# A change to a kernel

A Trainium2 kernel in Tile for eight cores. Each change is traced through the code before it is run; then its result is given, and at the end why.

## The inputs

From the reference program:

~~~python
kernel_name = 'mk_seq_postln_d1_jaxref_r8_1ad984'
~~~

The reference program's inputs, by name, type and shape, before any split over the cores:

~~~text
L0_attn_x: bfloat16 [8, 512, 256]
L0_attn_Wq: bfloat16 [256, 256]
L0_attn_Wk: bfloat16 [64, 256]
L0_attn_Wv: bfloat16 [64, 256]
L0_attn_Wo: bfloat16 [256, 256]
L0_ffn_w_gate: bfloat16 [256, 1024]
L0_ffn_w_up: bfloat16 [256, 1024]
L0_ffn_w_down: bfloat16 [1024, 256]
~~~

## The kernel

This version passes the check below.

~~~python
import numpy as np
import ml_dtypes
import concourse.bass as bass
import concourse.tile as tile
from concourse import mybir
BF = mybir.dt.bfloat16
F32 = mybir.dt.float32
A = mybir.AluOpType
F = mybir.ActivationFunctionType
SCALE = 8.0 ** -0.5
EPS = 1e-5
S, D, H, G = 512, 256, 32, 8
SETS = [(0, 0), (0, 1), (0, 2), (1, 0), (1, 1), (1, 2), (2, 0), (2, 1)]
BLOCKS = [(0, 128), (128, 128), (256, 128), (384, 64), (448, 64)]
def input_shard_spec():
    return {"L0_attn_x": (("core_a", "core_b", "hbm"), None, None)}
def _consts():
    ident = np.eye(128, dtype=np.float32)
    pq = np.zeros((128, 256), np.float32)
    for i in range(3):
        for r in range(4):
            for d in range(8):
                rho, col = 32 * i + 8 * r + d, 32 * r + 8 * i + d
                pq[rho, col] = 1.0
                e, sgn = (d - 4, 1.0) if d >= 4 else (d + 4, -1.0)
                pq[32 * i + 8 * r + e, 128 + col] = sgn
    pkv = np.zeros((128, 192), np.float32)
    for g in range(G):
        for d in range(8):
            c = 8 * g + d
            pkv[c, c] = 1.0
            e, sgn = (d - 4, 1.0) if d >= 4 else (d + 4, -1.0)
            pkv[8 * g + e, 64 + c] = sgn
            pkv[64 + c, 128 + c] = 1.0
    sel = np.zeros((128, 8, 128), np.float32)
    ones = np.zeros((128, 24), np.float32)
    par_of = (np.arange(128) // 32) % 2
    ones[:, 16] = par_of == 0
    ones[:, 17] = par_of == 1
    for s, (t, i) in enumerate(SETS):
        for r in range(4):
            for d in range(8):
                sel[8 * s + d, s, 32 * r + 8 * i + d] = 1.0
                sel[64 + 8 * s + d, s, 32 * r + 8 * i + d] = 1.0
            ones[32 * r + 24 + i, 2 * s + r % 2] = 1.0
            ones[32 * r + 27 + i, 2 * s + r % 2] = 1.0
    inv = 1.0 / 10000.0 ** (np.arange(0, 8, 2, dtype=np.float32) / 8)
    fr = np.einsum("i,j->ij", np.arange(S, dtype=np.float32), inv.astype(np.float32))
    emb = np.concatenate([fr, fr], -1)
    cos = np.tile(np.cos(emb).T, (16, 1))
    sin = np.tile(np.sin(emb).T, (16, 1))
    kcs = np.concatenate([cos[:64], sin[64:]], 0)
    return ident, pq, pkv, ones, cos, sin, kcs, sel
def kernel(tc, ins, outs):
    nc = tc.nc
    out = outs[0]
    x = ins["L0_attn_x"]
    ident, pq, pkv, ones, cos, sin, kcs, sel = _consts()
    bf = ml_dtypes.bfloat16
    cat = lambda *ps: np.ascontiguousarray(np.concatenate(ps, 1))
    c_a = nc.inline_tensor(cat(ident, pkv).astype(bf), name="c_a")
    c_b = nc.inline_tensor(cat(kcs).astype(bf), name="c_b")
    c_c = nc.inline_tensor(cat(pq, cos[:, :128], sin[:, :128], sel[:, 0, :]).astype(bf), name="c_c")
    c_d = nc.inline_tensor(cat(cos[:, 128:], sin[:, 128:]).astype(bf), name="c_d")
    c_e = nc.inline_tensor(np.ascontiguousarray(sel[:, 1:].reshape(128, 896)).astype(bf), name="c_e")
    c_f = nc.inline_tensor(np.ascontiguousarray(ones), name="c_f")
    import contextlib
    with contextlib.ExitStack() as es:
        cp = es.enter_context(tc.tile_pool(name="const", bufs=1))
        wp = es.enter_context(tc.tile_pool(name="work", bufs=2))
        pp = es.enter_context(tc.tile_pool(name="probs", bufs=4))
        psS = es.enter_context(tc.tile_pool(name="psS", bufs=2, space=bass.MemoryType.PSUM))
        psM = es.enter_context(tc.tile_pool(name="psM", bufs=4, space=bass.MemoryType.PSUM))
        ms = contextlib.ExitStack()
        ms.enter_context(tc.manual_schedule(engines={mybir.EngineType.PE, mybir.EngineType.Activation, mybir.EngineType.DVE, mybir.EngineType.Pool}))
        ca = cp.tile([128, 320], BF, name="ca")
        kcst = cp.tile([128, S], BF, name="kcst")
        cc_ = cp.tile([128, 640], BF, name="cc_")
        trig = cp.tile([128, 2, 384], BF, name="trig")
        selt = cp.tile([128, 7, 128], BF, name="selt")
        onesf = cp.tile([128, 24], F32, name="onesf")
        xs = cp.tile([128, 4, D], BF, name="xs")
        wq = cp.tile([96, 3, D], BF, name="wq")
        wkv = cp.tile([128, D], BF, name="wkv")
        wo = cp.tile([128, 2, D], BF, name="wo")
        wg = cp.tile([128, 2, 1024], BF, name="wg")
        wu = cp.tile([128, 2, 1024], BF, name="wu")
        wd = cp.tile([128, 2, 4, D], BF, name="wd")
        xv = x[0, :, :].rearrange("(t p) d -> p t d", p=128)
        nc.scalar.dma_start(out=ca[:], in_=c_a[:, :])
        nc.sync.dma_start(out=wkv[:64, :], in_=ins["L0_attn_Wk"][:, :])
        nc.sync.dma_start(out=wkv[64:, :], in_=ins["L0_attn_Wv"][:, :])
        nc.scalar.dma_start(out=xs[:, 0:2, :], in_=xv[:, 0:2, :])
        nc.sync.dma_start(out=xs[:, 2:4, :], in_=xv[:, 2:4, :])
        nc.scalar.dma_start(out=kcst[:], in_=c_b[:, :])
        nc.sync.dma_start(out=wq[:, 0:2, :], in_=ins["L0_attn_Wq"][0:192, :].rearrange("(t p) d -> p t d", p=96))
        nc.sync.dma_start(out=cc_[:], in_=c_c[:, :])
        nc.sync.dma_start(out=onesf[:], in_=c_f[:, :])
        nc.sync.dma_start(out=wq[:64, 2, :], in_=ins["L0_attn_Wq"][192:256, :])
        nc.sync.dma_start(out=selt[:], in_=c_e[:, :].rearrange("p (a s) -> p a s", a=7))
        nc.sync.dma_start(out=trig[:], in_=c_d[:, :].rearrange("p (a s) -> p a s", a=2))
        nc.sync.dma_start(out=wo[:], in_=ins["L0_attn_Wo"][:, :].rearrange("(t p) d -> p t d", p=128))
        nc.sync.dma_start(out=wg[:], in_=ins["L0_ffn_w_gate"][:, :].rearrange("(t p) i -> p t i", p=128))
        nc.sync.dma_start(out=wu[:], in_=ins["L0_ffn_w_up"][:, :].rearrange("(t p) i -> p t i", p=128))
        nc.sync.dma_start(out=wd[:], in_=ins["L0_ffn_w_down"][:, :].rearrange("(h j r) n -> j h r n", h=2, r=4))
        idt = ca[:, 0:128]
        pkvt = ca[:, 128:320]
        pqt = cc_[:, 0:256]
        trig0 = cc_[:, 256:512].rearrange("p (a s) -> p a s", a=2)
        sel0 = cc_[:, 512:640]
        zero = cp.tile([128, 512], BF, name="zero")
        nc.vector.memset(zero[:], 0.0)
        mhalf = cp.tile([128, 1], F32, name="mhalf")
        nc.gpsimd.memset(mhalf[:], -0.5)
        id2 = cp.tile([128, 128], BF, name="id2")
        nc.gpsimd.tensor_scalar(id2[:], idt, 2.0, None, op0=A.mult)
        xT = cp.tile([128, 2, S], BF, name="xT")
        wqT = cp.tile([128, 3, 2, 256], BF, name="wqT")
        wkvT = cp.tile([128, 2, 192], BF, name="wkvT")
        woT = cp.tile([128, 2, D], BF, name="woT")
        QT = cp.tile([128, 3, S], BF, name="QT")
        KR = cp.tile([128, S], BF, name="KR")
        KF = cp.tile([128, 8, S], BF, name="KF")
        KP = [[cp.tile([128, S], BF, name="KP%d_%d" % (i, j)) for j in range(2)] for i in range(8)]
        V = cp.tile([128, 4, G, 9], BF, name="V")
        nc.gpsimd.memset(V[:, :, :, 8:9], 1.0)
        work = [0.0]
        def mm(o_, l_, r_, start, stop):
            nc.tensor.matmul(o_, l_, r_, start=start, stop=stop)
            n = 1
            for k in r_.shape[1:]:
                n *= k
            work[0] += n * l_.shape[0] / 128.0
        def tr(o_, i_, id_):
            nc.tensor.transpose(o_, i_, id_)
            work[0] += i_.shape[1] * i_.shape[0] / 128.0
        def warm(dst, n):
            nc.tensor.matmul(dst, zero[:, 0:128], zero[:, 0:n], start=True, stop=True)
            work[0] += n
        du = psM.tile([128, 512], F32, name="du", tag="om")
        for _ in range(6):
            warm(du[:], 512)
        pkw = psM.tile([128, 2, 192], F32, name="pkw", tag="om")
        for kt in range(2):
            mm(pkw[:, kt, :], wkv[:, kt * 128:(kt + 1) * 128], pkvt, True, True)
        nc.vector.tensor_copy(wkvT[:], pkw[:])
        pt = [psM.tile([128, 2, 256], BF, name="ptx", tag="om") for _ in range(2)]
        for hf in range(2):
            for tt in range(2):
                for kt in range(2):
                    tr(pt[hf][:, kt, tt * 128:(tt + 1) * 128], xs[:, 2 * hf + tt, kt * 128:(kt + 1) * 128], idt)
        nc.vector.tensor_copy(xT[:, :, 0:256], pt[0][:])
        nc.scalar.copy(xT[:, :, 256:512], pt[1][:])
        scA = psS.tile([128, 1024], F32, name="sc", tag="sc")
        scB = psS.tile([128, 1024], F32, name="sc", tag="sc")
        def wq_t(t, dst):
            n = 96 if t < 2 else 64
            for kt in range(2):
                mm(dst[:, kt * 256:(kt + 1) * 256], wq[:n, t, kt * 128:(kt + 1) * 128], pqt[:n, :], True, True)
        def q_mm(t, c0, cn, da, dr):
            for o_, lo in ((da, 0), (dr, 128)):
                for kt in range(2):
                    mm(o_, wqT[:, t, kt, lo:lo + 128], xT[:, kt, c0:c0 + cn], kt == 0, kt == 1)
        def q_rope(dst, pa, pr, shape, cos_, sin_):
            ta = wp.tile([128, 384], BF, name="ta")
            tb = wp.tile([128, 384], BF, name="tb")
            n = 1
            for k in shape:
                n *= k
            va, vb = ta[:, 0:n], tb[:, 0:n]
            if len(shape) == 2:
                va, vb = (v.rearrange("p (t q) -> p t q", t=shape[0]) for v in (va, vb))
            nc.vector.tensor_tensor(va, pa, cos_, op=A.mult)
            nc.vector.tensor_tensor(vb, pr, sin_, op=A.mult)
            nc.vector.tensor_tensor(dst, va, vb, op=A.add)
        pka = psM.tile([128, 512], F32, name="pka", tag="om")
        for hf in range(2):
            for kt in range(2):
                mm(pka[:, hf * 256:(hf + 1) * 256], wkvT[:, kt, 0:128], xT[:, kt, hf * 256:(hf + 1) * 256], kt == 0, kt == 1)
        for hf in range(2):
            cs = slice(hf * 256, (hf + 1) * 256)
            nc.vector.tensor_tensor(KR[:, cs], pka[:, cs], kcst[:, cs], op=A.mult)
        wq_t(0, scA[:, 0:512])
        nc.scalar.copy(wqT[:, 0].rearrange("p k c -> p (k c)"), scA[:, 0:512])
        wq_t(1, scA[:, 512:1024])
        nc.scalar.copy(wqT[:, 1].rearrange("p k c -> p (k c)"), scA[:, 512:1024])
        pk = psM.tile([128, 512], F32, name="pk", tag="om")
        mm(pk[:], sel0, KR[:], True, True)
        q_mm(0, 0, 128, scB[:, 0:128], scB[:, 128:256])
        wq_t(2, scB[:, 512:1024])
        nc.scalar.activation(KP[0][0][:], pk[:], F.Identity, scale=onesf[:, 16:17], bias=onesf[:, 0:1])
        q_rope(QT[:, 0, 0:128], scB[:, 0:128], scB[:, 128:256], (128,), trig0[:, 0, :], trig0[:, 1, :])
        nc.scalar.copy(wqT[:, 2].rearrange("p k c -> p (k c)"), scB[:, 512:1024])
        nc.vector.tensor_scalar(KP[0][1][:], pk[:], onesf[:, 17:18], onesf[:, 1:2], op0=A.mult, op1=A.add)
        def setup_rest():
            def kp_set(s, tag, engs):
                pk = psM.tile([128, 512], F32, name="pk", tag="om")
                mm(pk[:], selt[:, s - 1, :], KR[:], True, True)
                nc.vector.tensor_copy(KF[:, s, :], pk[:])
                for par in range(2):
                    engs[par].tensor_scalar(KP[s][par][:], KF[:, s, :], onesf[:, 16 + par:17 + par], onesf[:, 2 * s + par:2 * s + par + 1], op0=A.mult, op1=A.add)
            kp_set(1, "u", (nc.vector, nc.vector))
            pv = psM.tile([128, 4, 64], F32, name="pv", tag="om")
            for kt in range(4):
                for k2 in range(2):
                    mm(pv[:, kt, :], xT[:, k2, kt * 128:(kt + 1) * 128], wkvT[:, k2, 128:192], k2 == 0, k2 == 1)
            nc.vector.tensor_copy(V[:, :, :, 0:8], pv[:].rearrange("p k (g d) -> p k g d", g=G))
            yield
            kp_set(2, "om", (nc.vector, nc.gpsimd))
            yield
            kp_set(3, "om", (nc.gpsimd, nc.gpsimd))
            yield
            pa = psM.tile([128, 2, 128], F32, name="pa", tag="om")
            pr = psM.tile([128, 2, 128], F32, name="pr", tag="om")
            for t in (1, 2):
                q_mm(t, 0, 128, pa[:, t - 1, :], pr[:, t - 1, :])
            q_rope(QT[:, 1:3, 0:128], pa[:], pr[:], (2, 128), *(trig0[:, k:k + 1, :].to_broadcast([128, 2, 128]) for k in range(2)))
            yield
            tag = ["g", "u"]
            for step in (4, 5, "q0", 6, "q1", 7, "q2"):
                if isinstance(step, int):
                    kp_set(step, "om", (nc.gpsimd, nc.gpsimd))
                else:
                    t = int(step[1])
                    pa = psM.tile([128, 384], F32, name="pa", tag="om")
                    pr = psM.tile([128, 384], F32, name="pr", tag="om")
                    for o_, lo in ((pa, 0), (pr, 128)):
                        for kt in range(2):
                            mm(o_[:], wqT[:, t, kt, lo:lo + 128], xT[:, kt, 128:512], kt == 0, kt == 1)
                        if lo == 0:
                            yield
                    q_rope(QT[:, t, 128:512], pa[:], pr[:], (384,), trig[:, 0, :], trig[:, 1, :])
                yield
            woP = cp.tile([128, 2, 2, 128], BF, name="woP")
            for ot in range(2):
                nc.gpsimd.tensor_copy(woP[:, ot].rearrange("p j (h d) -> p j h d", d=8), wo[:, ot, :].rearrange("p (h j d) -> p j h d", j=2, d=8))
            yield
            pt = psM.tile([128, 2, D], BF, name="pto", tag="om")
            for kt in range(2):
                for ot in range(2):
                    tr(pt[:, kt, ot * 128:(ot + 1) * 128], woP[:, ot, kt, :], idt)
            nc.vector.tensor_copy(woT[:], pt[:])
        def scores_exp(b0, bn, heads, pad):
            sc = psS.tile([128, 1024], F32, name="sc", tag="sc")
            if pad > 0:
                warm(sc[:, 0:pad], pad)
            scv = sc[:].rearrange("p (b k j q) -> p b k j q", b=2, k=4, q=bn)
            for kt in range(4):
                for j in range(len(heads) // 2):
                    for b in range(2):
                        s, r = divmod(heads[j], 4)
                        p = 64 * b
                        mm(scv[:, b, kt, j, :], KP[s][r][p:p + 64, kt * 128:(kt + 1) * 128],
                           QT[p:p + 64, SETS[s][0], b0:b0 + bn], True, True)
            pr = pp.tile([128, 1024], BF, name="pr")
            nc.scalar.activation(pr[:], sc[:], F.Exp, scale=SCALE)
            return pr[:].rearrange("p (b k n) -> p b k n", b=2, k=4)
        def av(o, pr, heads, bn):
            for b in range(2):
                h = heads[0] + 2 * b
                for kt in range(4):
                    mm(o[:, h if bn == 128 else h // 2, :], pr[:, b, kt, :], V[:, kt, h // 4, :], kt == 0, kt == 3)
        def layernorm(dst, y, bn, eps):
            st = wp.tile([128, 6], F32, name="st")
            mv = wp.tile([128, 2], F32, name="mv")
            ve = wp.tile([128, 1], F32, name="ve")
            rs = wp.tile([128, 1], F32, name="rs")
            nc.vector.bn_stats(st[:bn, :], y)
            nc.vector.bn_aggr(mv[:bn, :], st[:bn, :])
            nc.vector.tensor_scalar(ve[:bn, :], mv[:bn, 1:2], eps, None, op0=A.add)
            nc.gpsimd.tensor_tensor(rs[:bn, :], ve[:bn, :], mhalf[:bn, :], op=A.pow)
            nc.vector.tensor_scalar(dst, y, mv[:bn, 0:1], rs[:bn, :], op0=A.subtract, op1=A.mult)
        ffn_done = [0]
        tail = [False]
        def post(bi, o):
            b0, bn = BLOCKS[bi]
            last = bi == len(BLOCKS) - 1
            def gap(n=1):
                for _ in range(n):
                    yield
            nh = H if bn == 128 else H // 2
            rd = wp.tile([128, H], F32, name="rd")
            on = wp.tile([128, 256], BF, name="on")
            nc.vector.reciprocal(rd[:, :nh], o[:, :, 8])
            if bn == 128:
                onv = on[:].rearrange("p (j h d) -> p h j d", j=2, d=8)
                ov = o[:].rearrange("p (h j) e -> p h j e", j=2)[:, :, :, 0:8]
                rv = rd[:].rearrange("p (h j) -> p h j", j=2).unsqueeze(3).to_broadcast([128, 16, 2, 8])
            else:
                onv = on[:, 0:128].rearrange("p (h d) -> p h d", d=8)
                ov = o[:, :, 0:8]
                rv = rd[:, :nh].unsqueeze(2).to_broadcast([128, nh, 8])
            nc.vector.tensor_tensor(onv, ov, rv, op=A.mult)
            yield from gap(3 if bn == 128 else 2)
            pt = psM.tile([128, 2, 128], BF, name="pt2", tag="om")
            if bn == 128:
                for j in range(2):
                    tr(pt[:, j, :], on[:, j * 128:(j + 1) * 128], idt)
            else:
                tr(pt[:, :, 0:64], on[:, 0:128], idt)
            oT = wp.tile([128, 2, 128], BF, name="oT")
            nc.vector.tensor_copy(oT[:, :, :bn], pt[:, :, :bn])
            yield from gap()
            pw = psM.tile([128, D], F32, name="pwo", tag="om")
            for kt in range(2):
                mm(pw[:bn, kt * 128:(kt + 1) * 128], xT[:, kt, b0:b0 + bn], idt, kt == 0, False)
            for kt in range(2):
                mm(pw[:bn, :], oT[:, kt, :bn], woT[:, kt, :], False, kt == 1)
            x1 = wp.tile([128, D], BF, name="x1", bufs=3)
            layernorm(x1[:bn, :], pw[:bn, :], bn, EPS)
            yield from gap(3)
            pt = psM.tile([128, 2, 128], BF, name="pt3", tag="om")
            for kt in range(2):
                tr(pt[:, kt, :bn], x1[:bn, kt * 128:(kt + 1) * 128], idt[:bn, :bn])
            x1T = wp.tile([128, 2, 128], BF, name="x1T")
            nc.vector.tensor_copy(x1T[:, :, :bn], pt[:, :, :bn])
            yield from gap()
            hs = []
            def up_half(pool_tile, w, hf, r0):
                for r in (r0, r0 + 1):
                    for kt in range(2):
                        mm(pool_tile[:, r, :bn], w[:, kt, bass.ds(hf * 512 + r, 128, step=4)], x1T[:, kt, :bn], kt == 0, kt == 1)
            while ffn_done[0] < bi:
                yield
            for hf in range(2):
                if last:
                    gu = psS.tile([128, 2, 4, 128], F32, name="gu", tag="sc")
                    pg, pu = gu[:, 0], gu[:, 1]
                else:
                    pg = psM.tile([128, 4, 128], F32, name="pg", tag="om")
                up_half(pg, wg, hf, 0)
                yield from gap()
                up_half(pg, wg, hf, 2)
                yield from gap()
                th = wp.tile([128, 4, 128], F32, name="th")
                silu = tail[0]
                if silu:
                    nc.scalar.activation(th[:, :, :bn], pg[:, :, :bn], F.Silu)
                else:
                    nc.scalar.activation(th[:, :, :bn], pg[:, :, :bn], F.Tanh, scale=0.5)
                if not last:
                    pu = psM.tile([128, 4, 128], F32, name="pu", tag="om")
                up_half(pu, wu, hf, 0)
                yield from gap()
                up_half(pu, wu, hf, 2)
                h = wp.tile([128, 4, 128], F32, name="h")
                a = wp.tile([128, 4, 128], F32, name="a")
                if silu:
                    nc.vector.scalar_tensor_tensor(h[:, :, :bn], th[:, :, :bn], 2.0, pu[:, :, :bn], op0=A.mult, op1=A.mult)
                    nc.scalar.activation(a[:, :, :bn], h[:, :, :bn], F.Abs)
                else:
                    g1 = wp.tile([128, 4, 128], F32, name="g1")
                    nc.vector.scalar_tensor_tensor(g1[:, :, :bn], th[:, :, :bn], 1.0, pg[:, :, :bn], op0=A.add, op1=A.mult)
                    nc.vector.tensor_tensor(h[:, :, :bn], g1[:, :, :bn], pu[:, :, :bn], op=A.mult)
                    nc.vector.tensor_scalar(a[:, :, :bn].bitcast(mybir.dt.int32), h[:, :, :bn].bitcast(mybir.dt.int32), 0x7FFFFFFF, None, op0=A.bitwise_and)
                mx = wp.tile([128, 2, 128], F32, name="mx")
                mn = wp.tile([128, 2, 128], F32, name="mn")
                av_ = a[:].rearrange("p (u v) q -> p u v q", v=2)
                nc.vector.tensor_tensor(mx[:, :, :bn], av_[:, :, 0, :bn], av_[:, :, 1, :bn], op=A.max)
                nc.vector.tensor_tensor(mn[:, :, :bn], av_[:, :, 0, :bn], av_[:, :, 1, :bn], op=A.min)
                lo = wp.tile([128, 128], F32, name="lo")
                hi = wp.tile([128, 128], F32, name="hi")
                th2 = wp.tile([128, 128], F32, name="th2")
                nc.vector.tensor_tensor(lo[:, :bn], mx[:, 0, :bn], mx[:, 1, :bn], op=A.min)
                nc.vector.tensor_tensor(hi[:, :bn], mn[:, 0, :bn], mn[:, 1, :bn], op=A.max)
                nc.vector.tensor_tensor(th2[:, :bn], lo[:, :bn], hi[:, :bn], op=A.max)
                mk = wp.tile([128, 4, 128], BF, name="mk")
                nc.vector.tensor_tensor(mk[:, :, :bn], a[:, :, :bn], th2[:, :bn].unsqueeze(1).to_broadcast([128, 4, bn]), op=A.is_ge)
                hh = wp.tile([128, 4, 128], BF, name="hh", tag="hh", bufs=3)
                (nc.vector if last and hf else nc.gpsimd).tensor_tensor(hh[:, :, :bn], mk[:, :, :bn], h[:, :, :bn], op=A.mult)
                hs.append(hh)
            ffn_done[0] += 1
            yield from gap(2)
            pd = psM.tile([128, D], F32, name="pd", tag="om")
            for kt in range(2):
                mm(pd[:bn, kt * 128:(kt + 1) * 128], x1T[:, kt, :bn], id2[:], kt == 0, False)
            for hf in range(2):
                for r in range(4):
                    mm(pd[:bn, :], hs[hf][:, r, :bn], wd[:, hf, r, :], False, hf == 1 and r == 3)
                if hf == 0:
                    yield from gap(4)
            ob = wp.tile([bn, D], BF, name="ob", tag="ob%d" % bi, bufs=1)
            every = cp.tile([bn, 8, D], BF, name="every%d" % bi)
            layernorm(ob[:bn, :], pd[:bn, :], bn, 4 * EPS)
            with tc.collective(replica_groups=[list(range(8))], shared_outs=[every[:]], sems=1) as cc:
                (recv,) = cc.sems
                cc.remote_dma_broadcast_einops(every[:], ob[:], remote_sem=recv, repeat="R p f -> S p R f")
                cc.wait_inc(recv, 16, acquire=[every[:]])
            nc.sync.dma_start(out=out[:, b0:b0 + bn, :].rearrange("r p f -> p r f"), in_=every[:bn])
            yield
        chunks = []
        for bi, (b0, bn) in enumerate(BLOCKS):
            if bn == 128:
                hl = [[4 * s + par, 4 * s + par + 2] for s in range(8) for par in range(2)]
            else:
                hl = [[4 * s + r for r in range(4)] for s in range(8)]
            for heads in hl:
                chunks.append((bi, b0, bn, heads, heads is hl[-1]))
        LAG = 2
        os_, prs = {}, {}
        active = [setup_rest()]
        def advance():
            for g in reversed(list(active)):
                if next(g, "end") == "end":
                    active.remove(g)
        def do_av(c):
            bi, b0, bn, heads, last = chunks[c]
            if bi not in os_:
                os_[bi] = psM.tile([128, H if bn == 128 else H // 2, 9], F32, name="o", tag="om")
            av(os_[bi], prs.pop(c), heads, bn)
            if last:
                active.append(post(bi, os_[bi]))
        for c, (bi, b0, bn, heads, last) in enumerate(chunks):
            pad = 0 if c == 0 else int(min(512, max(0, 950 - work[0])))
            work[0] = -pad
            prs[c] = scores_exp(b0, bn, heads, pad)
            if c >= LAG:
                do_av(c - LAG)
            advance()
        for c in range(len(chunks) - LAG, len(chunks)):
            do_av(c)
        ms.close()
        tail[0] = True
        while active:
            for g in reversed(list(active)):
                with tc.high_priority() if g is active[-1] else contextlib.nullcontext():
                    if next(g, "end") == "end":
                        active.remove(g)
~~~

## The check

Each version is built for the chip and then run in the instruction-level simulator with its race detector on. The run must end, and the outputs must be finite and agree with the reference within bounds. A version can fail by a data race, a semaphore race, a deadlock, NaN or inf, wrong values, a read of memory that it has not written, or a refusal by the build. The simulator fills memory that was never written with NaN and refuses most reads of bytes that still belong to an earlier tile. Tile gives a tile its slot at its first write; tiles of one tag take their slots in the order in which the code first writes them, while other ready work may be reordered; a deadlock over slots is found when the kernel is built. The race detector takes semaphore waits and drains, with what follows from them, as order. Queue order serves between TensorE's matmuls and transposes, except in the row-tile case below; on another engine it does not order a compute instruction's write after an earlier compute instruction's read, whatever the distance. It also counts as data races, when nothing orders them, two engines on one PSUM bank and 32-partition quadrant, reads included; two matmuls from different row tiles of one tiling mode into one bank and quadrant; and two Pool instructions in which different Q7 cores both read or both write the same 16 partitions, the cores being counted from each operand's start partition. A wait on an engine's compute instruction covers its earlier compute instructions. Most reads of SBUF or PSUM bytes last written under another tensor's name are refused, padding included.

## Change 1, to the kernel above

~~~diff
--- before.py
+++ after.py
@@ -11,7 +11,7 @@
 EPS = 1e-5
 S, D, H, G = 512, 256, 32, 8
 SETS = [(0, 0), (0, 1), (0, 2), (1, 0), (1, 1), (1, 2), (2, 0), (2, 1)]
-BLOCKS = [(0, 128), (128, 128), (256, 128), (384, 64), (448, 64)]
+BLOCKS = [(0, 128), (128, 128), (256, 64), (320, 64), (384, 64), (448, 64)]
 def input_shard_spec():
     return {"L0_attn_x": (("core_a", "core_b", "hbm"), None, None)}
 def _consts():
@@ -329,7 +329,7 @@
                 else:
                     pg = psM.tile([128, 4, 128], F32, name="pg", tag="om")
                 up_half(pg, wg, hf, 0)
-                yield from gap()
+                yield from gap(int(bn == 128))
                 up_half(pg, wg, hf, 2)
                 yield from gap()
                 th = wp.tile([128, 4, 128], F32, name="th")
@@ -341,7 +341,7 @@
                 if not last:
                     pu = psM.tile([128, 4, 128], F32, name="pu", tag="om")
                 up_half(pu, wu, hf, 0)
-                yield from gap()
+                yield from gap(int(bn == 128))
                 up_half(pu, wu, hf, 2)
                 h = wp.tile([128, 4, 128], F32, name="h")
                 a = wp.tile([128, 4, 128], F32, name="a")
@@ -370,7 +370,7 @@
                 (nc.vector if last and hf else nc.gpsimd).tensor_tensor(hh[:, :, :bn], mk[:, :, :bn], h[:, :, :bn], op=A.mult)
                 hs.append(hh)
             ffn_done[0] += 1
-            yield from gap(2)
+            yield from gap(2 if bn == 128 else 1)
             pd = psM.tile([128, D], F32, name="pd", tag="om")
             for kt in range(2):
                 mm(pd[:bn, kt * 128:(kt + 1) * 128], x1T[:, kt, :bn], id2[:], kt == 0, False)
@@ -378,7 +378,7 @@
                 for r in range(4):
                     mm(pd[:bn, :], hs[hf][:, r, :bn], wd[:, hf, r, :], False, hf == 1 and r == 3)
                 if hf == 0:
-                    yield from gap(4)
+                    yield from gap(4 if bn == 128 else 3)
             ob = wp.tile([bn, D], BF, name="ob", tag="ob%d" % bi, bufs=1)
             every = cp.tile([bn, 8, D], BF, name="every%d" % bi)
             layernorm(ob[:bn, :], pd[:bn, :], bn, 4 * EPS)
~~~

### Trace

1. Hunks in order.
 - `BLOCKS`: block 2 (256,128) becomes (256,64) and (320,64). There are six blocks and indices 0 to 5. It touches `chunks`, `os_`, `post`, tags `ob%d`, tiles `every%d`, and the collective count.
 - Two hunks make the gap between `up_half` halves zero for 64-wide blocks. They touch `pg`, `pu` (tag `om`).
 - `gap(2)` becomes 1 for 64-wide blocks, before `pd`.
 - `gap(4)` becomes 3 while `pd` is held.

2. Are the shapes right for b0=256 and 320? `QT[p:p + 64, ..., b0:b0 + bn]`, `xT[:, kt, b0:b0 + bn]` and `out[:, b0:b0 + bn, :]` cover 256..319 and 320..383, with no hole. For bn=64, `scv` is 2·4·2·64 = 1024 columns and `heads` has four entries. `r` takes 0 and 1 for j=0,1, matching `KP[s][r]`. `av` uses `h // 2` = 2s, then 2s+1, inside the 16 rows of `o`. Both bn branches of `post` hold for the new blocks.

3. Do the row tiles at p=0 and p=64 collide in PSUM? `scv[:, b, ...]` gives b=0 columns 0–511 and b=1 columns 512–1023, which are separate 2 KiB banks. The Trainium skill's PSUM page puts one bank at 512 fp32 values, so the two row tiles write different banks.

4. Advance counts of `post`, adv0 being the iteration of its last AV.
 - bn=128: adv0 `on`; 3 `pt2`; 4 `pwo`; 7 `pt3`; 8–11 first `pg`/`pu`; 11–14 second; 14 `ffn_done`; 16 `pd`; 20 finish.
 - bn=64: adv0; 2 `pt2`; 3 `pwo`; 6 `pt3`; 7 `pg`; 8 `pu`, then second `pg`; 9 `pu` and `ffn_done`; 10 `pd`; 13 finish.

5. Can the four `om` slots deadlock? Let T be the start of post1. Posts 2, 3, 4 start at T+8, T+16, T+24, and `advance` runs the newest first.
 - T+11: o3, pg1, pu1 live, plus pwo of post2: four. Post1 then frees two.
 - T+14: o3, pg1, pu1, plus pt3 of post2: four.
 - T+16: post3 frees o3; post2 writes `pu`, frees both, takes a new `pg`; post1 writes `pd`: two left.
 - T+17: o4, pd1, pg2, plus pu2: four, then two freed.
 - T+18: o4, pd1, pt2 of post3, then pd2: three left.
 - T+19: o4, pd1, pd2, plus pwo of post3: four.
 - T+20 frees pd1 and T+21 frees pd2.
 The count never reaches five. Between 64-wide neighbours at most three are live: at adv9 o, pg, pu; at adv11 o, pwo, pd.

6. Does the `hh` tag with `bufs=3` overflow? Post1 holds hh0 over T+11..16 and hh1 over T+14..20. Post2 writes hh0 at T+16, before post1 reads its own hh0 in that iteration: three live. At T+17 hh1 of post2 takes the slot freed at T+16: again three. Post3 starts at T+24, after post2 finished at T+21.

7. Does `x1T` (two buffers) hold? Post1 has it T+7..16, post2 T+14..18, post3 from T+22. At most two. `on` lives two or three advances, `x1` three, with posts seven or more apart. `th`, `h`, `a` now live within one advance.

8. Can `while ffn_done[0] < bi` stall? Post2 reaches it at T+15; post1 raised it to 2 at T+14. Post3 reaches it at T+23; post2 raised it to 3 at T+17. No extra spin arises.

9. The tail: post4 starts seven iterations before the loop ends, so it has run adv0..6 and holds no PSUM tile while the last two `do_av` calls run. Post3 has run through adv14 and is gone. In the tail post5 frees its `o`; post4 takes `pg` and ends by the seventh pass, raising `ffn_done` to 5 at the third. Post5 then uses `gu` under tag `sc`, whose two slots are free of scores after the last `Exp`. Post4 takes the `Silu` path with factor 2.0 and `Abs`, equal to the tanh form: (1+tanh(g/2))·g = 2·silu(g).

10. Accumulation with the zero gaps: each `up_half` group finishes kt=0,1 before the next `start`, so a cleared `has_written` bit breaks no open group. `pd` stays open across three yields in its own bank.

11. Sixth collective: `every%d` and `ob%d` are new names with their own tiles, written by the broadcast and `layernorm`, and `every%d` is read after `wait_inc(..., acquire=[every[:]])`. Growth is 4096 + 512 bytes per partition over roughly 130 KiB, far below the limit. How many collective semaphores the builder has is not printed.

12. Forecast: no fault was found. The riskiest point is the `om` occupancy at T+17 and T+19, exactly four; it is closed by `ffn_done` completing at adv9 and by `bufs=4`. A pass is expected.

Verdict before the run: it passes the check (chance of passing: 83 in 100).

### Result

The version passed the check.

## Why change 1 passed

A near version deadlocked:

~~~text
concourse.bass_interp.DeadlockException: Deadlock detected!
Tile pt2_1783 (needed by I-1784, InstMatmult from kernel.py::135) is waiting for a slot of tag 'om' of pool 'psM' (bufs=4); all of that tag's slots are held by o_1739, pd_1713, pg_1672, pu_1750.
If the tiles on a line above must be live at the same time, raise bufs= for their tag or give some of them another tag.
Core 0, ins I-1786, InstTensorCopy from kernel.py::302 deadlocked waiting for instruction I-1784, InstMatmult from kernel.py::135 to complete in instruction I-1786
Core 0, ins I-1787, InstMatmult from kernel.py::129 deadlocked waiting for instruction I-1784, InstMatmult from kernel.py::135 to start in instruction I-1787
[cut]
~~~

From that version to this one:

~~~diff
--- before.py
+++ after.py
@@ -330,5 +330,5 @@
                     pg = psM.tile([128, 4, 128], F32, name="pg", tag="om")
                 up_half(pg, wg, hf, 0)
-                yield from gap()
+                yield from gap(int(bn == 128))
                 up_half(pg, wg, hf, 2)
                 yield from gap()
@@ -342,5 +342,5 @@
                     pu = psM.tile([128, 4, 128], F32, name="pu", tag="om")
                 up_half(pu, wu, hf, 0)
-                yield from gap()
+                yield from gap(int(bn == 128))
                 up_half(pu, wu, hf, 2)
                 h = wp.tile([128, 4, 128], F32, name="h")
@@ -371,5 +371,5 @@
                 hs.append(hh)
             ffn_done[0] += 1
-            yield from gap(2)
+            yield from gap(2 if bn == 128 else 1)
             pd = psM.tile([128, D], F32, name="pd", tag="om")
             for kt in range(2):
@@ -379,5 +379,5 @@
                     mm(pd[:bn, :], hs[hf][:, r, :bn], wd[:, hf, r, :], False, hf == 1 and r == 3)
                 if hf == 0:
-                    yield from gap(4)
+                    yield from gap(4 if bn == 128 else 3)
             ob = wp.tile([bn, D], BF, name="ob", tag="ob%d" % bi, bufs=1)
             every = cp.tile([bn, 8, D], BF, name="every%d" % bi)
~~~

The tightest point is tag `om` of `psM`, `bufs=4`, where 128-wide block 1 meets the 64-wide blocks. Let `post` of block 1 start at T; blocks 2 and 3 start at T+8 and T+16.

In the near version, a 64-wide `post` takes its first `pg` at adv7 and `pu` at adv9, and finishes that pair only at adv10. At T+18, block 3's `pt2` is traced first, because `advance` goes newest first. The slots then hold block 4's `o` (since T+17), block 1's `pd` (T+16 to T+20), and block 2's `pg` (T+15) and `pu` (T+17). These match the message's `o_1739, pd_1713, pg_1672, pu_1750`; the block numbers are likely, as the message does not print them. The matmuls and DVE reads that must finish before those tiles are released come later in the PE and DVE orders, fixed by `manual_schedule`, behind the transpose into `pt2` and the copy that reads it, so `pt2_1783` waits for ever.

Here `yield from gap(int(bn == 128))` makes both inner gaps zero. Block 2 takes its pairs at T+15/T+16 and T+16/T+17 and has finished both by T+17. At T+18 `pt2` finds only `o` and `pd` held.

The rule comes from the message: all slots held means the tile waits. The shorter `pd` gaps are not what frees `pt2`.

On a chip. No chip run of this version is shown, and a pass in the simulator leaves that open.

The trace in hindsight. The forecast was right, for the real cause. Step 5 decided it: its T+18 line, "o4, pd1, pt2 of post3, then pd2", is the place where the near version stops, and its counts stand on recounting. Step 12 ranks T+17 and T+19 as riskiest; both do reach four.

Step 6 is false in "Post3 starts at T+24": it starts at T+16, as step 5 says, and its first `hh` falls at T+24. The limit of three still holds.

Step 7 is false in "`th`, `h`, `a` now live within one advance" for 128-wide blocks: there `th` is written at adv10 and used at adv11.

Step 11 left the builder's count of collective semaphores open; the pass settles it for six collectives.

To carry over. When blocks are made narrower, so that `post` generators start closer together, list the PSUM tiles held per advance in trace order, at the wide-to-narrow junction too, and check that a new tile's slot does not depend on work later in the same engine's order.
